# Building the self-looped adjacency on the Pool engine, and the constants set up for it

A Trainium2 kernel in raw Bass, reviewed for correctness before it was run.

## The reference

~~~python
import numpy as np
import jax
import jax.numpy as jnp
def _softmax(x, axis=-1):
    return jax.nn.softmax(x, axis=axis)
def _gelu(x):
    return jax.nn.gelu(x, approximate=True)
def _silu(x):
    return jax.nn.silu(x)
def _sigmoid(x):
    return jax.nn.sigmoid(x)
def _layernorm(x, axis=-1, eps=1e-05):
    m = jnp.mean(x, axis=axis, keepdims=True)
    v = jnp.var(x, axis=axis, keepdims=True)
    return (x - m) / jnp.sqrt(v + eps)
def _scatter_add(tgt, idx, src, axis=0):
    return tgt.at[idx].add(src)
def _segment_sum(src, seg, n):
    return jax.ops.segment_sum(src, seg, n)
kernel_name = 'mk_adj_preln_d4_adj_r2_9ab509'
def setup_inputs(seed: int=0):
    np.random.seed(seed)
    _w = jnp.asarray
    def _rec_inputs():
        import jax
        import jax.numpy as jnp
        _gk = jax.random.key(seed)
        x = 7.22e-05 + 1 * jax.random.normal(jax.random.fold_in(_gk, 1), (128, 128, 256), jnp.float32)
        _a = jax.random.bernoulli(jax.random.fold_in(_gk, 2), 0.125, (128, 128, 128))
        _a = jnp.logical_or(_a, jnp.swapaxes(_a, -1, -2))
        _a = jnp.logical_or(_a, jnp.eye(128, dtype=bool))
        _af = _a.astype(jnp.float32)
        _af = _af * jax.random.uniform(jax.random.fold_in(_gk, 3), (128, 128, 128), jnp.float32, 0.05, 1)
        adj = _af
        return (x, adj)
    x, adj = _rec_inputs()
    def _L0_gnn_setup():
        import jax, jax.numpy as jnp
        import numpy as np
        EPS_LN = 1e-05
        def hypergraph_conv(x, adj, W, b):
            N, C, _ = adj.shape
            H = (adj != 0).astype(x.dtype)
            w = adj.reshape(N, -1)[:, :C]
            xw = jnp.einsum('ncd,hd->nch', x, W)
            Dn = jnp.einsum('nce,ne->nc', H, w)
            Dn = jnp.where(Dn > 0, 1.0 / Dn, 0.0)
            Be = H.sum(axis=1)
            Be = jnp.where(Be > 0, 1.0 / Be, 0.0)
            m = Be[:, :, None] * jnp.einsum('nce,nch->neh', H, xw)
            out = Dn[:, :, None] * jnp.einsum('nce,neh->nch', H, m)
            return out + b
        def layer_norm(x, g, b):
            mu = jnp.mean(x, axis=-1, keepdims=True)
            var = jnp.var(x, axis=-1, keepdims=True)
            return (x - mu) * jax.lax.rsqrt(var + EPS_LN) * g + b
        key = jax.random.key(seed)
        ks = jax.random.split(key, 4)
        N, C, Din, Dh, Dout = (16, 512, 256, 512, 256)
        x = jax.random.normal(ks[0], (N, C, Din), dtype=jnp.float32)
        adj = jax.random.uniform(ks[1], (N, C, C), dtype=jnp.float32, minval=0.1, maxval=1.0)
        W1 = jax.random.normal(ks[2], (Dh, Din), dtype=jnp.float32) * (1.0 / np.sqrt(Din))
        b1 = jnp.zeros((Dh,), dtype=jnp.float32)
        gamma = jnp.ones((Dh,), dtype=jnp.float32)
        beta = jnp.zeros((Dh,), dtype=jnp.float32)
        W2 = jax.random.normal(ks[3], (Dout, Dh), dtype=jnp.float32) * (1.0 / np.sqrt(Dh))
        b2 = jnp.zeros((Dout,), dtype=jnp.float32)
        return {'x': x, 'adj': adj, 'W1': W1, 'b1': b1, 'gamma': gamma, 'beta': beta, 'W2': W2, 'b2': b2}
    _L0_gnn_all = _L0_gnn_setup()
    _L0_gnn_in = {k: v for k, v in _L0_gnn_all.items() if k in ('W1', 'b1', 'gamma', 'beta', 'W2', 'b2')}
    del _L0_gnn_all
    def _L1_gnn_setup():
        import jax, jax.numpy as jnp
        import numpy as np
        B, N, DIN, DOUT = (8, 1024, 256, 256)
        EDGE_P = 0.01
        def _gcn_norm(adj):
            A = (adj != 0).astype(adj.dtype)
            eye = jnp.eye(A.shape[-1], dtype=A.dtype)
            A = jnp.maximum(A, eye)
            deg = A.sum(axis=-1)
            dinv = jnp.where(deg > 0, jax.lax.rsqrt(deg), 0.0)
            return dinv[..., :, None] * A * dinv[..., None, :]
        key = jax.random.key(seed)
        k1, k2, k3, k4 = jax.random.split(key, 4)
        inputs = jax.random.normal(k1, (B, N, DIN), dtype=jnp.float32)
        adj = (jax.random.uniform(k2, (B, N, N)) < EDGE_P).astype(jnp.float32)
        W = jax.random.normal(k3, (DIN, DOUT), dtype=jnp.float32) / np.sqrt(DIN)
        b = jax.random.normal(k4, (DOUT,), dtype=jnp.float32) * 0.01
        return {'inputs': inputs, 'adj': adj, 'W': W, 'b': b}
    _L1_gnn_all = _L1_gnn_setup()
    _L1_gnn_in = {k: v for k, v in _L1_gnn_all.items() if k in ('W', 'b')}
    del _L1_gnn_all
    def _L2_gnn_setup():
        import jax, jax.numpy as jnp
        import numpy as np
        B, N, D_IN, D_OUT = (4, 2048, 256, 256)
        key = jax.random.key(seed)
        k1, k2, k3, k4 = jax.random.split(key, 4)
        x = jax.random.normal(k1, (B, N, D_IN), dtype=jnp.float32)
        A_shape = jax.random.uniform(k2, (B, N, N), dtype=jnp.float32)
        w = jax.random.normal(k3, (D_IN, D_OUT), dtype=jnp.float32)
        a = jax.random.normal(k4, (D_OUT,), dtype=jnp.float32)
        return {'x': x, 'A_shape': A_shape, 'w': w, 'a': a}
    _L2_gnn_all = _L2_gnn_setup()
    _L2_gnn_in = {k: v for k, v in _L2_gnn_all.items() if k in ('w', 'a')}
    del _L2_gnn_all
    def _L3_gnn_setup():
        import jax, jax.numpy as jnp
        import numpy as np
        B, N, F_IN, F_HID, F_OUT = (32, 512, 256, 256, 256)
        def _gcn_layer(x, adj, W, b):
            support = jnp.einsum('bnf,fh->bnh', x, W)
            return jnp.einsum('bnm,bmh->bnh', adj, support) + b
        key = jax.random.key(seed)
        ks = jax.random.split(key, 8)
        def xavier(k, fan_in, fan_out):
            bound = float(np.sqrt(6.0 / (fan_in + fan_out)))
            return jax.random.uniform(k, (fan_in, fan_out), jnp.float32, -bound, bound)
        return {'batch_graph': jax.random.normal(ks[0], (B, N, F_IN), jnp.float32), 'adj': jax.random.uniform(ks[1], (B, N, N), jnp.float32), 'W1': xavier(ks[2], F_IN, F_HID), 'b1': jnp.zeros((F_HID,), jnp.float32), 'W2': xavier(ks[3], F_HID, F_HID), 'b2': jnp.zeros((F_HID,), jnp.float32), 'W3': xavier(ks[4], F_HID, F_OUT), 'b3': jnp.zeros((F_OUT,), jnp.float32)}
    _L3_gnn_all = _L3_gnn_setup()
    _L3_gnn_in = {k: v for k, v in _L3_gnn_all.items() if k in ('W1', 'b1', 'W2', 'b2', 'W3', 'b3')}
    del _L3_gnn_all
    return {'x': x, 'adj': adj, 'L0_gnn_W1': _L0_gnn_in['W1'], 'L0_gnn_b1': _L0_gnn_in['b1'], 'L0_gnn_gamma': _L0_gnn_in['gamma'], 'L0_gnn_beta': _L0_gnn_in['beta'], 'L0_gnn_W2': _L0_gnn_in['W2'], 'L0_gnn_b2': _L0_gnn_in['b2'], 'L1_gnn_W': _L1_gnn_in['W'], 'L1_gnn_b': _L1_gnn_in['b'], 'L2_gnn_w': _L2_gnn_in['w'], 'L2_gnn_a': _L2_gnn_in['a'], 'L3_gnn_W1': _L3_gnn_in['W1'], 'L3_gnn_b1': _L3_gnn_in['b1'], 'L3_gnn_W2': _L3_gnn_in['W2'], 'L3_gnn_b2': _L3_gnn_in['b2'], 'L3_gnn_W3': _L3_gnn_in['W3'], 'L3_gnn_b3': _L3_gnn_in['b3']}
def reference(x, adj, L0_gnn_W1, L0_gnn_b1, L0_gnn_gamma, L0_gnn_beta, L0_gnn_W2, L0_gnn_b2, L1_gnn_W, L1_gnn_b, L2_gnn_w, L2_gnn_a, L3_gnn_W1, L3_gnn_b1, L3_gnn_W2, L3_gnn_b2, L3_gnn_W3, L3_gnn_b3):
    import jax
    import jax.numpy as jnp
    def _L0_gnn_ref(x, adj, W1, b1, gamma, beta, W2, b2):
        import jax, jax.numpy as jnp
        import numpy as np
        EPS_LN = 1e-05
        def hypergraph_conv(x, adj, W, b):
            N, C, _ = adj.shape
            H = (adj != 0).astype(x.dtype)
            w = adj.reshape(N, -1)[:, :C]
            xw = jnp.einsum('ncd,hd->nch', x, W)
            Dn = jnp.einsum('nce,ne->nc', H, w)
            Dn = jnp.where(Dn > 0, 1.0 / Dn, 0.0)
            Be = H.sum(axis=1)
            Be = jnp.where(Be > 0, 1.0 / Be, 0.0)
            m = Be[:, :, None] * jnp.einsum('nce,nch->neh', H, xw)
            out = Dn[:, :, None] * jnp.einsum('nce,neh->nch', H, m)
            return out + b
        def layer_norm(x, g, b):
            mu = jnp.mean(x, axis=-1, keepdims=True)
            var = jnp.var(x, axis=-1, keepdims=True)
            return (x - mu) * jax.lax.rsqrt(var + EPS_LN) * g + b
        h = jax.nn.relu(hypergraph_conv(x, adj, W1, b1))
        h = layer_norm(h, gamma, beta)
        y = hypergraph_conv(h, adj, W2, b2)
        return y + x
    def _L1_gnn_ref(inputs, adj, W, b):
        import jax, jax.numpy as jnp
        import numpy as np
        B, N, DIN, DOUT = (8, 1024, 256, 256)
        EDGE_P = 0.01
        def _gcn_norm(adj):
            A = (adj != 0).astype(adj.dtype)
            eye = jnp.eye(A.shape[-1], dtype=A.dtype)
            A = jnp.maximum(A, eye)
            deg = A.sum(axis=-1)
            dinv = jnp.where(deg > 0, jax.lax.rsqrt(deg), 0.0)
            return dinv[..., :, None] * A * dinv[..., None, :]
        norm = _gcn_norm(adj)
        h = jnp.einsum('bnf,fo->bno', inputs, W)
        agg = jnp.einsum('bnm,bmo->bno', norm, h)
        return jnp.tanh(agg + b)
    def _L2_gnn_ref(x, A_shape, w, a):
        import jax, jax.numpy as jnp
        import numpy as np
        B, N, D_IN, D_OUT = (4, 2048, 256, 256)
        y = x @ w
        s = y @ a
        A = s[..., :, None] + s[..., None, :]
        A = jnp.tanh(A / 8.0) * 8.0
        A = jnp.where(A >= 0, A, 0.1 * A)
        A = jnp.exp(A) * A_shape
        A = A / jnp.sum(A, axis=-1, keepdims=True)
        A = A * jnp.sum(A_shape, axis=-1, keepdims=True)
        out = A @ x @ w
        return out
    def _L3_gnn_ref(batch_graph, adj, W1, b1, W2, b2, W3, b3):
        import jax, jax.numpy as jnp
        import numpy as np
        B, N, F_IN, F_HID, F_OUT = (32, 512, 256, 256, 256)
        def _gcn_layer(x, adj, W, b):
            support = jnp.einsum('bnf,fh->bnh', x, W)
            return jnp.einsum('bnm,bmh->bnh', adj, support) + b
        x = jax.nn.relu(_gcn_layer(batch_graph, adj, W1, b1))
        x = jax.nn.relu(_gcn_layer(x, adj, W2, b2))
        out = _gcn_layer(x, adj, W3, b3)
        return out
    h = jnp.maximum(_layernorm(x, axis=-1), 0.0)
    x = x + _L0_gnn_ref(h, adj, L0_gnn_W1, L0_gnn_b1, L0_gnn_gamma, L0_gnn_beta, L0_gnn_W2, L0_gnn_b2)
    h = jnp.maximum(_layernorm(x, axis=-1), 0.0)
    x = x + _L1_gnn_ref(h, adj, L1_gnn_W, L1_gnn_b)
    h = jnp.maximum(_layernorm(x, axis=-1), 0.0)
    x = x + _L2_gnn_ref(h, adj, L2_gnn_w, L2_gnn_a)
    h = jnp.maximum(_layernorm(x, axis=-1), 0.0)
    x = x + _L3_gnn_ref(h, adj, L3_gnn_W1, L3_gnn_b1, L3_gnn_W2, L3_gnn_b2, L3_gnn_W3, L3_gnn_b3)
    return x
_drawn_inputs = setup_inputs
def setup_inputs(seed=0):
    import zlib
    import numpy as np
    out = dict(_drawn_inputs(seed))
    spreads = {'L0_gnn_b1': (0.0, 0.1),
     'L0_gnn_gamma': (1.0, 0.2),
     'L0_gnn_beta': (0.0, 0.1),
     'L0_gnn_b2': (0.0, 0.607),
     'L3_gnn_b1': (0.0, 0.8),
     'L3_gnn_b2': (0.0, 2.0),
     'L3_gnn_b3': (0.0, 2.0)}
    factors = {'L1_gnn_b': 63.917}
    for name, (base, spread) in spreads.items():
        noise = np.random.default_rng([zlib.crc32(name.encode()), seed]).standard_normal(out[name].shape)
        drawn = base * np.exp(spread * noise) if base else spread * noise
        out[name] = jnp.asarray(drawn.astype(out[name].dtype))
    for name, factor in factors.items():
        out[name] = (out[name] * factor).astype(out[name].dtype)
    return out
~~~

## The kernel before

This version passed the check below.

Parts that the change does not touch are left out, as marked.

~~~python
from contextlib import ExitStack
import concourse.bass as bass
from concourse import mybir
from concourse.alu_op_type import AluOpType as ALU
F32 = mybir.dt.float32
F32R = mybir.dt.float32r
ACT = mybir.ActivationFunctionType
P = 128
J = 2
STREAMS = ("A", "B", "C", "D")
LN_EPS = 1e-5
TINY = 1.1754944e-38
LEAK = 0.1
WARM = 18
ORDER = {
    "PE": (
         "G 0U 0W G shifts 0U G 0W 1U 0U 1W 0W 1U G 1W 2U 0U 2W 1U 0W 2U 1W 2W 1U 3S 1W 3U 2U 3W 2W 3S 2U 3U G 4U 2W 4W 3W "
         "5U 3S 5W 4U 3U 6U 4W 6W 0U 5U G 0W G 5W 3W 3S 6U 1U 6W 4U 1W 0U 3U 4W 0W 2U 5U 3W 2W 5W 1U 6U 1W 4U 6W",
         "0U 4W 3S 0W 5U 2U 3U 5W 2W 3W G 6U 1U 1W 4U 6W",
         "4W 0U 3S 5U 0W 3U 5W G 2U 3W 2W 6U 1U 6W 0U 4U 1W 4W 0W 5U 2U G 5W 3S 2W 6U 1U 6W 1W 0U 3U 0W 3S 2U 3W 2W 1U 3U "
         "1W 3W 4U 4W 2U 4U 2W 3S 5U 4W 3U 5W 5U 3W 3S 6U 5W 3U 6W 3W 4U 6U 4W 6W 4U 5U 4W 5W 5U 6U 5W 6W 6U 6W"),
    "ACT": (
         "B high G H0 0U B G 0W H0 B 0U R 0Z high high SH SH G H0 1U 0U 0W high high high high R SH R 0Z R B H0 1U G 0W 1W "
         "2U SH 0Z 0U 2W 1W 1U 2U 0W 2X 0Z 2W 2Y 1U 3T 3E 1W 2X 3U 2U 2Y 3T 2W 3E 1W B 3W 2U 3U G 4U 2X 2W SH 4W H0 2Y 5U "
         "3T 3E 3W B 5W 4U 2X 6U 3U H0 4W 2Y 0U B G 5U SH 0W G 5W 3T 3E 0Z 6U 3W 1U 4U H0 0U 3U 1W 4W 0W 2U 5U 0Z 2W 5W 1U "
         "6U",
         "3W 2X 4U 2Y 0U 3T 4W 3E 1W SH 5U 2U 0W 3U R B 5W 2W 0Z H0 1U G 6U",
         "3W 2X R R 4U R R 2Y SH 4W 3T 0U 3E 5U H0 1W B 0W 3U G 2U R 5W B 0Z SH 6U 2W 1U 3W 0U 4U 2X H0 2Y 4W 1W 5U 0W G "
         "2U 3T 3E 5W SH 0Z 6U 2W 1U 2X 0U 3U 2Y 1W 3T 0W 2U 3E 0Z 2W 1U 3U 3W 2X 4U 1W 3W 2U 2Y 4U 4W 3T 2W 3E 5U 4W 2X "
         "3U 5W 2Y 5U 3T 3E 6U 5W 3U 3W 4U 6U 3W 4W 4U 5U 4W 5W 5U 6U 5W 6U"),
    "DVE": (
         "T X XA spread T low DA 0U DB X scaled XA DC 0W DA T DB DD 0S DC X DD 0A XA T centred 0U X XA low 0W DA low DB 1U "
         "0U 0S DC low 0A DD low 1W 1S low 1A low 0W 1U DA 0S DB 0A DC 1W 1S DD 2U 1A 2W 0U 1U 2S 0W 2A 2U 0S 0A 1W 1S 2W "
         "1A 2S 1U 2A 3L 3E 3R 1W 3I 1S 3U 3J T 2U 1A 3W 3S 2W 3A X 3L 3E 3R 3I 3J 2S 2U 3U 2A DA 4U XA DB T DC 2W DD 4W "
         "3W 3S 3A X 2S 5U 2A 3L 3E 5W 3R 3I 3J 4U XA 6U 3U 4W T 6W 0U DA DB DC 5U DD 0W 0S 5W DA 0A DB 3W 3S DC 3A DD X "
         "3L 6U 3E 3R 3I 3J 1U 6W 4U XA 1W 1S 1A 0U 3U T 4W 0W 0S 2U 0A 5U 3W 3S 2W 3A 5W 2S 1U 2A 6U 1W 1S 4U 1A 6W 0U 4W",
         "X XA 3L 3E 3R 0W 5U 2U 0S 3U 3I 0A 3J 5W 2W 3W 3S 3A 2S 2A 1U DA DB 6U T DC 1W 4U 1S DD 1A 0U 4W 6W",
         "X XA 3L 0W 3R 3E 5U 3I 2U 0S 3U 5W 3J 0A 2W 3W 3S 2S 3A 2A T X 1U 6U DA DB DC DD 1W 1S 1A 4U 6W XA 4W 0U 3L 3E "
         "5U 3R 0W 3I 3J 0S 3U T 0A 5W DA DB 2U DC 3W 3S DD 2W 3A X 6U 1U 6W 2S 2A 0U 4U XA 1W 1S 4W 1A 0W 5U 0S DA 2U 5W "
         "DB 0A DC DD 3L 3R 2W 3I 3E 3J 6U 1U 2S 6W 2A 1W 1S 1A 0U 3U 0W 0S 2U 0A 3L 3W 3R 2W 3E 3I 3S 3J 3A 2S 1U 3U 2A "
         "1W 1S 3W 1A 3S 3A 4U 4W 2U 4U 2W 3L 2S 3R 2A 3E 4W 5U 3I 3J 5W 3U 3W 5U 3S 3L 3A 3E 3R 5W 3I 6U 3J 3U 6W 3W 3S "
         "4U 3A 6U 4W 6W 4U 5U 4W 5W 5U 6U 5W 6W 6U 6W"),
    "POOL": (
         "AT TB N0 AT TB DI N0 DI AT TB NZ N0 AT TB N0 RX RX RB RB RH NZ DI RX RH N1 RB DI RH NZ N1 RX 2A RB RH N2 NZ 2N "
         "2A N1 N2 2N AT N1 TB N3 2A X3 N2 N0 AT 2N 2A N3 TB N2 X3 DI N0 2N TB DI RX RB RH NZ N3 X3 N0 N1",
         "RX RB NZ 2A N3 N2 RH 2N DI AT N1 TB N0 X3",
         "AT RX RB NZ 2A RH N3 N2 AT X3 2N N1 N0 DI TB RX RB RH TB NZ AT DI N3 2A X3 N2 N0 2N RX N1 RB RH DI NZ 2A N2 2N "
         "N1 RX RB RH NZ 2A N3 X3 N2 N1 N3 2N X3 2A N2 2N N3 X3 N3 X3"),
    "SP": (
         "W W D D W F F F F D X X X W D X R R W D R T O W D X D T R O X T O X",
         "W R F D O X T",
         "F R T O T O O O O O W W W R R R R F F F F D D X X T T T T"),
}
def ordered(engine, groups):
    first, turn, last = ORDER[engine]
    first, turn, last = first.split(), turn.split(), last.split()
    turns = len(STREAMS) * groups - (first + last).count(turn[0])
    done = {}
    for step in first + turns * turn + last:
        n = done.get(step, 0)
        done[step] = n + 1
        yield STREAMS[n % len(STREAMS)], step, n // len(STREAMS)
def program(nc, xs, adj_t, adj_r, w1t, w2t, l1w, l2w, l2wt, l3w1, l3w2, l3w3, cols, b1, b2, l1b, l3b1, l3b2, l3b3, out):
    GROUPS = xs.shape[0]
    D = l1w.shape[2]
    DC = D // P
    DH = w1t.shape[2]
    HC = DH // P
    with ExitStack() as ctx:
        def sb(name, shape, dt=F32):
            return ctx.enter_context(nc.sbuf_tensor(name, shape, dt))
        sems = {}
        PER_STREAM = ("x_loaded", "tf_loaded", "t_loaded", "r_loaded", "first_row_loaded", "diagonal_loaded", "stored")
        def sem(name, s=""):
            key = f"{name}_{s}" if name in PER_STREAM else name
            if key not in sems:
                sems[key] = ctx.enter_context(nc.semaphore(key))
            return sems[key]
        WIDTH = {"0W": (DC, DH), "1W": (HC, D), "2W": (DC, D), "3W": (DC, D), "4W": (DC, D), "5W": (DC, D), "6W": (DC, D)}
        W_STEPS = tuple(WIDTH)
        U_STEPS = tuple(f"{i}U" for i in range(7))
        WHI = {step: sb(f"WHI{step}", [P, *shape], F32R) for step, shape in WIDTH.items()}
        WLO = {step: sb(f"WLO{step}", [P, *shape], F32R) for step, shape in WIDTH.items()}
        COLS = sb("COLS", [P, 2 * HC + DC])
        GAMMA, BETA, ACOL = COLS[:, 0:HC], COLS[:, HC:2 * HC], COLS[:, 2 * HC:]
        B1 = sb("B1", [P, DH])
        B2, L1B, L3B1, L3B2, L3B3 = (sb(n, [P, D]) for n in ("B2", "L1B", "L3B1", "L3B2", "L3B3"))
        BIAS = {"4W": L3B1, "5W": L3B2}
        BW = sb("BW", [P, D])
        WA = sb("WA", [P, D])
        SPREAD = sb("SPREAD", [P, HC + DC, P])
        IDENT = sb("IDENT", [P, P])
        OFFDIAG = sb("OFFDIAG", [P, P])
        ONES = sb("ONES", [P, P])
        MONE, MHALF, LEAST, EPS = (sb(n, [P, J]) for n in ("MONE", "MHALF", "LEAST", "EPS"))
        def per_stream(name, *shape, dt=F32):
            return {s: sb(f"{name}_{s}", [P, *shape], dt) for s in STREAMS}
        X = per_stream("X", J, D)
        T = per_stream("T", J, P)
        TF = per_stream("TF", J, P)
        R = per_stream("R", J, P)
        BHT = per_stream("BHT", J, P + 2)
        DIAG = per_stream("DIAG", J)
        HT = per_stream("HT", J, P)
        AT = per_stream("AT", J, P)
        G = per_stream("G", J, P + 2)
        GZ = per_stream("GZ", J, P)
        H = per_stream("H", J, D)
        H0 = per_stream("H0", J, D)
        UHI = per_stream("UHI", J * DH, dt=F32R)
        ULO = per_stream("ULO", J * DH, dt=F32R)
        Z = per_stream("Z", J, DH)
        RES = per_stream("RES", J, D)
        TMP = per_stream("TMP", J, D)
        AE = per_stream("AE", J, P)
        O = per_stream("O", J, D)
        BN = per_stream("BN", J, 6)
        MV = per_stream("MV", J, 2)
        LN = per_stream("LN", 4, J)
        VE, NMU, RSTD, NB = range(4)
        ST = per_stream("ST", 12, J)
        CNT, CNM, BE, DNM, DNI, DN, S2, DG1, DINV, S8, RSR, RSA = range(12)
        RR = per_stream("RR", J)
        JUNK = per_stream("JUNK", J, P)
        DNS, DGH = ({s: G[s][:, :, P + i] for s in STREAMS} for i in range(2))
        WIDE = [ctx.enter_context(nc.psum_tensor(f"WIDE{n}", [P, J, 512], F32)) for n in range(2)]
        BANK = [ctx.enter_context(nc.psum_tensor(f"BANK{n}", [P, 512], F32)) for n in range(4)]
        WIDE_STEPS = ("0W", "1U", "shifts")
        def banks_for(step):
            return WIDE if step in WIDE_STEPS else BANK
        TURN, LAST_USER, users = {}, {}, {True: [], False: []}
        for user in ordered("PE", GROUPS):
            alike, banks = users[user[1] in WIDE_STEPS], banks_for(user[1])
            TURN[user] = len(alike) % len(banks)
            if len(alike) >= len(banks):
                LAST_USER[user] = alike[-len(banks)]
            alike.append(user)
        def bank(s, step, k):
            return banks_for(step)[TURN[s, step, k]]
        SETUP = bank("A", "shifts", 0)
        W1, W2, W2G = sb("W1", [P, DC, DH]), sb("W2", [P, HC, D]), sb("W2G", [P, HC, D])
        L2WT = TMP["D"]
        RAW = {"0W": W1, "1W": W2, "2W": O["A"], "3W": O["B"], "4W": O["C"], "5W": O["D"], "6W": H["D"]}
        block = ctx.enter_context(nc.Block())
        def pair(a):
            return a.unsqueeze(1).to_broadcast([P, J, a.shape[-1]])
        def done_at(s, k):
            return len(STREAMS) * k + STREAMS.index(s) + 1
        def passed(s, k, per_pass=(1,)):
            return dict(dma=16 * (k + 1), v=[J * done_at(s, k) - J + j + 1 for j in range(J)],
                        **{f"n{m}": m * done_at(s, k) for m in per_pass})
        def run(engine, parts, per_pass=(1,)):
            for s, step, k in ordered(engine, GROUPS):
                parts[step](s, passed(s, k, per_pass), k)
        @block.sync
        def _(sp):
            def load_x(s, group, n):
                if n is not None:
                    sp.wait_ge(sem("rest_x"), n)
                sp.dma_start(X[s][:, :, :], xs[group, STREAMS.index(s)]).then_inc(sem("x_loaded", s), 16)
            def load_front(s, group, n):
                if n is not None:
                    sp.wait_ge(sem("ht_ready"), n)
                sp.dma_start(TF[s][:, :, :], adj_t[group, STREAMS.index(s)]).then_inc(sem("tf_loaded", s), 16)
            def load_first_row(s, group, n):
                if n is not None:
                    sp.wait_ge(sem("pG"), n)
                sp.dma_start(BHT[s][:, :, P:P + 1], adj_t[group, STREAMS.index(s), :, :, 0:1], allow_slow_non_contiguous=True)\
                    .then_inc(sem("first_row_loaded", s), 16)
            def load_diagonal(s, group, n):
                if n is not None:
                    sp.wait_ge(sem("deg_ready"), n)
                rows = adj_r[group, STREAMS.index(s)]
                diagonal = bass.AP(rows.tensor, rows.offset, [[J * P + 1, P], [P, J], [1, 1]])
                sp.dma_start(DIAG[s][:, :].unsqueeze(2), diagonal, allow_slow_non_contiguous=True)\
                    .then_inc(sem("diagonal_loaded", s), 16)
            def load_r(s, group, n):
                if n is not None:
                    sp.wait_ge(sem("rr_ready"), n)
                sp.dma_start(R[s][:, :, :], adj_r[group, STREAMS.index(s)]).then_inc(sem("r_loaded", s), 16)
            def load_t(s, group, n):
                if n is not None:
                    sp.wait_ge(sem("p6U"), n)
                sp.dma_start(T[s][:, :, :], adj_t[group, STREAMS.index(s)]).then_inc(sem("t_loaded", s), 16)
            def load(s):
                for part in (load_front, load_x, load_first_row, load_diagonal):
                    part(s, 0, None)
            def load_rest(s):
                for part in (load_r, load_t):
                    part(s, 0, None)
            def store(s, group, n):
                sp.wait_ge(sem("c6W"), n)
                sp.dma_start(out[group, STREAMS.index(s)], O[s][:, :, :]).then_inc(sem("stored", s), 16)
            load("A")
            sp.dma_start(W1[:, :, :], w1t).then_inc(sem("w1_loaded"), 16)
            sp.dma_start(COLS[:, :], cols).then_inc(sem("cols_loaded"), 16)
            load("B")
            sp.dma_start(W2[:, :, :], w2t).then_inc(sem("w2_loaded"), 16)
            sp.dma_start(L2WT[:, :, :], l2wt).then_inc(sem("l2wt_loaded"), 16)
            sp.dma_start(B1[:, :], b1.partition_broadcast(P)).then_inc(sem("b1_loaded"), 16)
            load("C")
            sp.dma_start(B2[:, :], b2.partition_broadcast(P)).then_inc(sem("b2_loaded"), 16)
            load("D")
# ... lines 204 to 219 left out
        def _(pe):
            def shifts(s, c, k):
# ... lines 222 to 231 left out
                for m in range(HC):
                    last = nc.tensor.matmul(SETUP[:, 1, 0:D], ONES[:, :], W2G[:, m, :], start=(m == 0), stop=(m == HC - 1))
                last.then_inc(sem("shift_products"), 1)
            FREED = {"G": "cG", "3S": "sums_done", **{step: f"l{step}" for step in U_STEPS}, **{step: f"c{step}" for step in W_STEPS},
                     "4W": "b4W", "5W": "b5W", "shifts": "w2c_ready"}
            FREED_BY = {"c0W": J, "l1U": J, "c1W": J, "c2W": J, "c3W": J}
# ... lines 238 to 241 left out
            def incidences(s, c, k):
# ... lines 243 to 245 left out
                for j in range(J):
                    last = nc.tensor.matmul(bank(s, "G", k)[:, j * (P + 2):(j + 1) * (P + 2)], HT[s][:, j, :], BHT[s][:, j, :],
                                            start=True, stop=True)
                last.then_inc(sem("pG"), 1)
# ... lines 250 to 301 left out
            def spread_scores(s, c, k):
                pe.wait_ge(sem("s8_ready"), c["n1"])
                bank_free(s, "3S", k)
                for j in range(J):
                    last = nc.tensor.transpose(bank(s, "3S", k)[:, j * P:(j + 1) * P], ST[s][:, S8, j:j + 1].to_broadcast([P, P]),
                                               IDENT[:, :])
                last.then_inc(sem("p3S"), 1)
            pe.wait_ge(sem("ones_ready"), 1)
            for _ in range(WARM):
                nc.tensor.matmul(SETUP[:, 0, 0:P], ONES[:, :], ONES[:, :], start=True, stop=True)
            parts = {
                "shifts": shifts, "G": incidences, "1U": unit_hidden, "3S": spread_scores,
                "0U": unit("0U", H0, lambda s, j: G[s][:, j, 0:P], "cG", rows="h0_ready"),
                "2U": unit("2U", H, lambda s, j: AT[s][:, j, :], "at_ready", rows="h1_ready"),
                "3U": unit("3U", H, lambda s, j: AE[s][:, j, :], "ae_ready"),
                "4U": unit("4U", H, lambda s, j: T[s][:, j, :], rows="h3_ready"),
# ... lines 318 to 322 left out
        def _(act):
            LOADED = {"0W": "w1_loaded", **{step: f"raw_loaded_{step}" for step in W_STEPS[2:]}}
# ... lines 325 to 343 left out
            def by_members(s, c, k):
                act.wait_ge(sem("be_ready"), c["n1"])
                for j in range(J):
                    last = nc.scalar.activation(BHT[s][:, j, 0:P], HT[s][:, j, :], ACT.Copy, scale=ST[s][:, BE, j:j + 1])
                last.then_inc(sem("bht_ready"), 1)
            def take_g(s, c, k):
# ... lines 350 to 410 left out
        def _(dve):
            def low_weights(s, c, k):
# ... lines 413 to 415 left out
                nc.vector.tensor_tensor(WLO[step][:, :, :], RAW[step][:, :, :], WHI[step][:, :, :].bitcast(F32),
                                        ALU.subtract).then_inc(sem("weights_split"), 1)
            def spread_columns(s, c, k):
                dve.wait_ge(sem("cols_loaded"), 16)
                for m in range(HC):
                    nc.vector.tensor_scalar(SPREAD[:, m, :], ONES[:, :], BETA[:, m:m + 1], None, ALU.mult)
                for m in range(DC):
                    last = nc.vector.tensor_scalar(SPREAD[:, HC + m, :], ONES[:, :], ACOL[:, m:m + 1], None, ALU.mult)
                last.then_inc(sem("spread_ready"), 1)
            def scaled_weights(s, c, k):
                dve.wait_ge(sem("w2_loaded"), 16)
                for m in range(HC):
                    last = nc.vector.tensor_scalar(W2G[:, m, :], W2[:, m, :], GAMMA[:, m:m + 1], None, ALU.mult)
                last.then_inc(sem("w2g_ready"), 1)
            def centred_weights(s, c, k):
# ... lines 431 to 433 left out
                for m in range(HC):
                    last = nc.vector.scalar_tensor_tensor(W2[:, m, :], SETUP[:, 1, 0:D], -1.0 / DH, W2G[:, m, :], ALU.mult, ALU.add)
                last.then_inc(sem("w2c_ready"), 1)
            def stats(src, tag, ready=None):
# ... lines 438 to 454 left out
            def members(s, c, k):
                dve.wait_ge(sem("tf_loaded", s), c["dma"])
                for j in range(J):
                    last = nc.vector.tensor_scalar(HT[s][:, j, :], TF[s][:, j, :], 0.0, 0.0, ALU.not_equal, ALU.add,
                                                   accum_out=ST[s][:, CNT, j:j + 1])
                last.then_inc(sem("ht_ready"), 1)
            def degrees(s, c, k):
                dve.wait_ge(sem("diagonal_loaded", s), c["dma"])
                dve.wait_ge(sem("cG"), c["n1"])
                nc.vector.tensor_scalar(ST[s][:, DNM, :], DNS[s], TINY, None, ALU.max).then_inc(sem("dnm"), 1)
                nc.vector.scalar_tensor_tensor(ST[s][:, DG1, :], DIAG[s][:, :], 0.0, DGH[s], ALU.is_equal, ALU.add)\
                    .then_inc(sem("deg_ready"), 1)
            def degrees_inverse(s, c, k):
                dve.wait_ge(sem("dnm"), c["n1"])
                nc.vector.reciprocal(ST[s][:, DNI, :], ST[s][:, DNM, :]).then_inc(sem("dni"), 1)
            def degrees_positive(s, c, k):
                dve.wait_ge(sem("dni"), c["n1"])
                nc.vector.scalar_tensor_tensor(ST[s][:, DN, :], DNS[s], 0.0, ST[s][:, DNI, :], ALU.is_gt, ALU.mult)\
                    .then_inc(sem("dn_ready"), 1)
            def shift_scale(s, c, k):
                dve.wait_ge(sem("dn_ready"), c["n1"])
                nc.vector.tensor_tensor(ST[s][:, S2, :], ST[s][:, DN, :], DGH[s], ALU.mult).then_inc(sem("s2_ready"), 1)
            def low(step):
                def f(s, c, k):
                    dve.wait_ge(sem(f"c{step}"), c["n1"])
                    nc.vector.tensor_tensor(ULO[s][:, 0:J * D], bank(s, step, k)[:, :], UHI[s][:, 0:J * D].bitcast(F32),
                                            ALU.subtract).then_inc(sem(f"l{step}"), 1)
                return f
            def low_hidden(s, c, k):
                for j in range(J):
                    dve.wait_ge(sem("c1U"), c["v"][j])
                    half = slice(j * DH, (j + 1) * DH)
                    nc.vector.tensor_tensor(ULO[s][:, half], bank(s, "1U", k)[:, j, :], UHI[s][:, half].bitcast(F32),
                                            ALU.subtract).then_inc(sem("l1U"), 1)
            def hidden(s, c, k):
                if k == 0:
                    dve.wait_ge(sem("b1_loaded"), 16)
                dve.wait_ge(sem("dn_ready"), c["n1"])
                for j in range(J):
                    dve.wait_ge(sem("p0W"), c["v"][j])
                    nc.vector.scalar_tensor_tensor(Z[s][:, j, :], bank(s, "0W", k)[:, j, :], ST[s][:, DN, j:j + 1], B1[:, :],
                                                   ALU.mult, ALU.add).then_inc(sem("c0W"), 1)
            def conv_out(s, c, k):
                dve.wait_ge(sem("rest_ready"), c["n1"])
                dve.wait_ge(sem("p1W"), c["n1"])
                for j in range(J):
                    nc.vector.scalar_tensor_tensor(RES[s][:, j, :], bank(s, "1W", k)[:, j * D:(j + 1) * D],
                                                   ST[s][:, DN, j:j + 1], RES[s][:, j, :], ALU.mult, ALU.add)\
                        .then_inc(sem("c1W"), 1)
            def gcn_out(s, c, k):
                if k == 0:
                    dve.wait_ge(sem("bias_loaded"), 4 * 16)
                dve.wait_ge(sem("dinv"), c["n1"])
                dve.wait_ge(sem("p2W"), c["n1"])
                for j in range(J):
                    nc.vector.scalar_tensor_tensor(TMP[s][:, j, :], bank(s, "2W", k)[:, j * D:(j + 1) * D],
                                                   ST[s][:, DINV, j:j + 1], L1B[:, :], ALU.mult, ALU.add)\
                        .then_inc(sem("c2W"), 1)
            def biased(step):
                def f(s, c, k):
                    dve.wait_ge(sem(f"p{step}"), c["n1"])
                    rows = bank(s, step, k)[:, :].rearrange("p (j d) -> p j d", j=J)
                    nc.vector.tensor_tensor(H[s][:, :, :], rows, pair(BIAS[step][:, :]), ALU.add).then_inc(sem(f"b{step}"), 1)
                return f
            def leak(s, c, k):
                dve.wait_ge(sem("both_exp"), c["n1"])
                to = bank(s, "3S", k)[:, 0:J * P]
                nc.vector.tensor_tensor(to, to, AE[s][:, :, :], ALU.max).then_inc(sem("e_ready"), 1)
            def attend(s, c, k):
                dve.wait_ge(sem("t_loaded", s), c["dma"])
                dve.wait_ge(sem("e_ready"), c["n1"])
                nc.vector.tensor_tensor(AE[s][:, :, :], bank(s, "3S", k)[:, 0:J * P], T[s][:, :, :],
                                        ALU.mult).then_inc(sem("ae_ready"), 1)
            def attention_sums(s, c, k):
                dve.wait_ge(sem("e_ready"), c["n1"])
                for j in range(J):
                    last = nc.vector.scalar_tensor_tensor(Z[s][:, j, 0:P], bank(s, "3S", k)[:, j * P:(j + 1) * P], 1.0,
                                                          R[s][:, j, :], ALU.mult, ALU.mult, accum_out=ST[s][:, RSA, j:j + 1])
                last.then_inc(sem("sums_done"), 1)
            def sums_inverse(s, c, k):
                dve.wait_ge(sem("sums_done"), c["n1"])
                nc.vector.reciprocal(ST[s][:, RSA, :], ST[s][:, RSA, :]).then_inc(sem("rsa_inverse"), 1)
            def sums_ratio(s, c, k):
                dve.wait_ge(sem("rsr_ready"), c["n1"])
                dve.wait_ge(sem("rsa_inverse"), c["n1"])
                nc.vector.tensor_tensor(RR[s][:, :], ST[s][:, RSA, :], ST[s][:, RSR, :], ALU.mult).then_inc(sem("rr_ready"), 1)
            def attention_out(s, c, k):
                dve.wait_ge(sem("rr_ready"), c["n1"])
                dve.wait_ge(sem("p3W"), c["n1"])
                for j in range(J):
                    nc.vector.scalar_tensor_tensor(RES[s][:, j, :], bank(s, "3W", k)[:, j * D:(j + 1) * D],
                                                   RR[s][:, j:j + 1], RES[s][:, j, :], ALU.mult, ALU.add)\
                        .then_inc(sem("c3W"), 1)
            def last_out(s, c, k):
                dve.wait_ge(sem("stored", s), c["dma"])
                dve.wait_ge(sem("x3b_ready"), c["n1"])
                dve.wait_ge(sem("p6W"), c["n1"])
                nc.vector.tensor_tensor(O[s][:, :, :], bank(s, "6W", k)[:, :], RES[s][:, :, :], ALU.add).then_inc(sem("c6W"), 1)
            parts = {"low": low_weights, "spread": spread_columns, "scaled": scaled_weights, "centred": centred_weights,
                     "X": stats(X, "0"), "XA": aggregate("0"), "T": members,
                     "DA": degrees, "DB": degrees_inverse, "DC": degrees_positive, "DD": shift_scale, "0W": hidden,
                     "0S": stats(Z, "z", "hidden_ready"), "0A": aggregate("z"), "1W": conv_out, "1S": stats(RES, "1", "c1W"),
                     "1A": aggregate("1"), "2W": gcn_out, "2S": stats(RES, "2", "x2_ready"), "2A": aggregate("2"),
                     "3L": leak, "3E": attend, "3R": attention_sums,
                     "3I": sums_inverse, "3J": sums_ratio, "3W": attention_out, "3S": stats(RES, "3", "c3W"),
                     "3A": aggregate("3"), "4W": biased("4W"), "5W": biased("5W"), "6W": last_out, **{step: low(step) for step in U_STEPS}, "1U": low_hidden}
            dve.wait_ge(sem("ones_ready"), 1)
            run("DVE", parts)
        @block.gpsimd
        def _(pool):
            for s in STREAMS:
                nc.gpsimd.memset(BHT[s][:, :, P + 1], 1.0)
            nc.gpsimd.memset(ONES[:, :], 1.0).then_inc(sem("ones_ready"), 1)
            nc.gpsimd.memset(EPS[:, :], LN_EPS)
            for s in STREAMS:
                nc.gpsimd.memset(LN[s][:, :, :], 0.0).then_inc(sem("stored", s), 16)
            nc.gpsimd.memset(MONE[:, :], -1.0)
            nc.gpsimd.memset(LEAST[:, :], TINY)
            nc.gpsimd.memset(MHALF[:, :], -0.5).then_inc(sem("mhalf_ready"), 1)
            nc.gpsimd.memset(IDENT[:, :], 0.0).then_inc(sem("zeros_ready"), 1)
            pool.wait_ge(sem("zeros_ready"), 1)
            nc.gpsimd.affine_select(out=IDENT[:, :], in_=IDENT[:, :], compare_op=ALU.not_equal, fill=1.0, base=0,
                                    pattern=[[-1, P]], channel_multiplier=1).then_inc(sem("ident_ready"), 1)
            pool.wait_ge(sem("ident_ready"), 1)
            nc.gpsimd.tensor_tensor(OFFDIAG[:, :], ONES[:, :], IDENT[:, :], ALU.subtract).then_inc(sem("offdiag_ready"), 1)
            pool.wait_ge(sem("mhalf_ready"), 1)
            pool.wait_ge(sem("offdiag_ready"), 1)
            def norm(tag, scale=None):
                def f(s, c, k):
                    ve, nmu, rstd, nb = (LN[s][:, i, :] for i in (VE, NMU, RSTD, NB))
                    if scale is not None:
                        pool.wait_ge(sem("dinv"), c["n1"])
                    pool.wait_ge(sem("mv" + tag), c["n4"])
                    nc.gpsimd.tensor_tensor(ve, MV[s][:, :, 1], EPS[:, :], ALU.add).then_inc(sem("ve" + tag), 1)
                    if tag != "z":
                        nc.gpsimd.tensor_tensor(nmu, MV[s][:, :, 0], MONE[:, :], ALU.mult)
                    pool.wait_ge(sem("ve" + tag), c["n1"])
                    nc.gpsimd.tensor_tensor(rstd, ve, MHALF[:, :], ALU.pow)\
                        .then_inc(sem("lnz_ready" if tag == "z" else "rstd" + tag), 1)
                    if tag == "z":
                        return
                    pool.wait_ge(sem("rstd" + tag), c["n1"])
                    if scale is not None:
                        nc.gpsimd.tensor_tensor(rstd, rstd, ST[s][:, scale, :], ALU.mult).then_inc(sem("rstd_scaled"), 1)
                        pool.wait_ge(sem("rstd_scaled"), c["n1"])
                    nc.gpsimd.tensor_tensor(nb, nmu, rstd, ALU.mult).then_inc(sem(f"ln{tag}_ready"), 1)
                return f
            def with_loops(s, c, k):
                pool.wait_ge(sem("ht_ready"), c["n1"])
                nc.gpsimd.tensor_tensor(AT[s][:, :, :], HT[s][:, :, :], pair(OFFDIAG[:, :]), ALU.mult)\
                    .then_inc(sem("at_offdiag"), 1)
                pool.wait_ge(sem("at_offdiag"), c["n1"])
                nc.gpsimd.tensor_tensor(AT[s][:, :, :], AT[s][:, :, :], pair(IDENT[:, :]), ALU.add).then_inc(sem("at_ready"), 1)
            def members_share(s, c, k):
                pool.wait_ge(sem("ht_ready"), c["n1"])
                nc.gpsimd.tensor_tensor(ST[s][:, CNM, :], ST[s][:, CNT, :], LEAST[:, :], ALU.add).then_inc(sem("cnm"), 1)
                pool.wait_ge(sem("cnm"), c["n1"])
                nc.gpsimd.tensor_tensor(ST[s][:, BE, :], ST[s][:, CNM, :], MONE[:, :], ALU.pow).then_inc(sem("be_ready"), 1)
            def gcn_degrees(s, c, k):
                pool.wait_ge(sem("deg_ready"), c["n1"])
                nc.gpsimd.tensor_tensor(ST[s][:, DINV, :], ST[s][:, DG1, :], MHALF[:, :], ALU.pow).then_inc(sem("dinv"), 1)
            def rest_x(s, c, k):
                pool.wait_ge(sem("x_loaded", s), c["dma"])
                pool.wait_ge(sem("stored", s), c["dma"])
                pool.wait_ge(sem("shift_ready"), c["n1"])
                nc.gpsimd.tensor_tensor(RES[s][:, :, :], TMP[s][:, :, :], X[s][:, :, :], ALU.add).then_inc(sem("rest_x"), 1)
            def rest_b2(s, c, k):
                if k == 0:
                    pool.wait_ge(sem("b2_loaded"), 16)
                pool.wait_ge(sem("rest_x"), c["n1"])
                nc.gpsimd.tensor_tensor(RES[s][:, :, :], RES[s][:, :, :], pair(B2[:, :]), ALU.add).then_inc(sem("rest_b2"), 1)
            def rest_h(s, c, k):
                pool.wait_ge(sem("h0_ready"), c["v"][J - 1])
                pool.wait_ge(sem("rest_b2"), c["n1"])
                nc.gpsimd.tensor_tensor(RES[s][:, :, :], RES[s][:, :, :], H0[s][:, :, :], ALU.add).then_inc(sem("rest_ready"), 1)
            def gcn_add(s, c, k):
                for j in range(J):
                    pool.wait_ge(sem("tanh_ready"), c["v"][j])
                    nc.gpsimd.tensor_tensor(RES[s][:, j, :], RES[s][:, j, :], TMP[s][:, j, :], ALU.add)\
                        .then_inc(sem("x2_ready"), 1)
            def weighted(s, c, k):
                if k == 0:
                    pool.wait_ge(sem("w2c_ready"), 1)
                pool.wait_ge(sem("h2_ready"), c["v"][J - 1])
                nc.gpsimd.tensor_tensor(Z[s][:, :, 0:D], H[s][:, :, :], pair(WA[:, :]), ALU.mult)\
                    .then_inc(sem("weighted_ready"), 1)
            def last_bias(s, c, k):
                if k == 0:
                    pool.wait_ge(sem("bias_loaded"), 4 * 16)
                pool.wait_ge(sem("h3_ready"), c["v"][J - 1])
                nc.gpsimd.tensor_tensor(RES[s][:, :, :], RES[s][:, :, :], pair(L3B3[:, :]), ALU.add).then_inc(sem("x3b_ready"), 1)
            parts = {"N0": norm("0"), "TB": members_share, "AT": with_loops, "DI": gcn_degrees, "RX": rest_x, "RB": rest_b2, "RH": rest_h,
                     "NZ": norm("z"), "N1": norm("1", DINV), "2A": gcn_add, "N2": norm("2"), "2N": weighted, "N3": norm("3"),
                     "X3": last_bias}
            run("POOL", parts, per_pass=(1, 4))
def kernel(x, adj, L0_gnn_W1, L0_gnn_b1, L0_gnn_gamma, L0_gnn_beta, L0_gnn_W2, L0_gnn_b2, L1_gnn_W, L1_gnn_b,
           L2_gnn_w, L2_gnn_a, L3_gnn_W1, L3_gnn_b1, L3_gnn_W2, L3_gnn_b2, L3_gnn_W3, L3_gnn_b3):
    import numpy as np
    import concourse.bacc as bacc
    from concourse.bass_utils import run_bass_kernel_spmd as launch
    x, adj = np.asarray(x), np.asarray(adj)
    n, c, d = x.shape
    g = n // (len(STREAMS) * J)
    def grouped(a):
        return a.reshape(g, len(STREAMS), J, a.shape[1], a.shape[2]).transpose(0, 1, 3, 2, 4)
    def chunked(w):
        w = np.asarray(w)
        return w.reshape(-1, P, w.shape[1]).transpose(1, 0, 2)
    def column(v):
        return np.asarray(v).reshape(-1, P).T
    arrays = {
        "xs": grouped(x), "adj_t": grouped(adj.transpose(0, 2, 1)), "adj_r": grouped(adj),
        "w1t": chunked(np.asarray(L0_gnn_W1).T), "w2t": chunked(np.asarray(L0_gnn_W2).T), "l1w": chunked(L1_gnn_W),
        "l2w": chunked(L2_gnn_w), "l2wt": chunked(np.asarray(L2_gnn_w).T), "l3w1": chunked(L3_gnn_W1),
        "l3w2": chunked(L3_gnn_W2), "l3w3": chunked(L3_gnn_W3),
        "cols": np.concatenate([column(L0_gnn_gamma), column(L0_gnn_beta), column(L2_gnn_a)], axis=1),
        "b1": L0_gnn_b1, "b2": L0_gnn_b2, "l1b": L1_gnn_b, "l3b1": L3_gnn_b1, "l3b2": L3_gnn_b2, "l3b3": L3_gnn_b3}
    arrays = {k: np.ascontiguousarray(np.asarray(a)) for k, a in arrays.items()}
    nc = bacc.Bacc("TRN2", target_bir_lowering=False, num_devices=1)
    args = {k: nc.dram_tensor(f"in_{k}", a.shape, mybir.dt.from_np(a.dtype), kind="ExternalInput").ap()
            for k, a in arrays.items()}
    out = nc.dram_tensor("out_rows", arrays["xs"].shape, F32, kind="ExternalOutput").ap()
    program(nc, **args, out=out)
    r = launch(nc, [{f"in_{k}": a for k, a in arrays.items()}], core_ids=[0])
    rows = r.results[0]["out_rows"]
    return rows.transpose(0, 1, 3, 2, 4).reshape(n, c, d)
~~~

## The change

The GCN layer needs the membership mask with its diagonal forced to one. The earlier version multiplied `HT` by an off-diagonal mask and then added the identity, two dependent Pool passes with a semaphore wait between them. This version writes `AT` from `HT` directly with one `affine_select` per graph of the pair, which keeps off-diagonal entries and fills 1.0 where the partition index equals the column index. The `OFFDIAG` constant, its setup instruction and two semaphores are no longer needed and are removed.

~~~diff
--- before.py
+++ after.py
@@ -89,9 +89,8 @@
         BW = sb("BW", [P, D])
         WA = sb("WA", [P, D])
         SPREAD = sb("SPREAD", [P, HC + DC, P])
         IDENT = sb("IDENT", [P, P])
-        OFFDIAG = sb("OFFDIAG", [P, P])
         ONES = sb("ONES", [P, P])
         MONE, MHALF, LEAST, EPS = (sb(n, [P, J]) for n in ("MONE", "MHALF", "LEAST", "EPS"))
         def per_stream(name, *shape, dt=F32):
             return {s: sb(f"{name}_{s}", [P, *shape], dt) for s in STREAMS}
@@ -574,12 +573,10 @@
             nc.gpsimd.memset(IDENT[:, :], 0.0).then_inc(sem("zeros_ready"), 1)
             pool.wait_ge(sem("zeros_ready"), 1)
             nc.gpsimd.affine_select(out=IDENT[:, :], in_=IDENT[:, :], compare_op=ALU.not_equal, fill=1.0, base=0,
                                     pattern=[[-1, P]], channel_multiplier=1).then_inc(sem("ident_ready"), 1)
+            pool.wait_ge(sem("mhalf_ready"), 1)
             pool.wait_ge(sem("ident_ready"), 1)
-            nc.gpsimd.tensor_tensor(OFFDIAG[:, :], ONES[:, :], IDENT[:, :], ALU.subtract).then_inc(sem("offdiag_ready"), 1)
-            pool.wait_ge(sem("mhalf_ready"), 1)
-            pool.wait_ge(sem("offdiag_ready"), 1)
             def norm(tag, scale=None):
                 def f(s, c, k):
                     ve, nmu, rstd, nb = (LN[s][:, i, :] for i in (VE, NMU, RSTD, NB))
                     if scale is not None:
@@ -600,12 +597,12 @@
                     nc.gpsimd.tensor_tensor(nb, nmu, rstd, ALU.mult).then_inc(sem(f"ln{tag}_ready"), 1)
                 return f
             def with_loops(s, c, k):
                 pool.wait_ge(sem("ht_ready"), c["n1"])
-                nc.gpsimd.tensor_tensor(AT[s][:, :, :], HT[s][:, :, :], pair(OFFDIAG[:, :]), ALU.mult)\
-                    .then_inc(sem("at_offdiag"), 1)
-                pool.wait_ge(sem("at_offdiag"), c["n1"])
-                nc.gpsimd.tensor_tensor(AT[s][:, :, :], AT[s][:, :, :], pair(IDENT[:, :]), ALU.add).then_inc(sem("at_ready"), 1)
+                for j in range(J):
+                    last = nc.gpsimd.affine_select(out=AT[s][:, j, :], in_=HT[s][:, j, :], compare_op=ALU.not_equal, fill=1.0, base=0,
+                                                   pattern=[[-1, P]], channel_multiplier=1)
+                last.then_inc(sem("at_ready"), 1)
             def members_share(s, c, k):
                 pool.wait_ge(sem("ht_ready"), c["n1"])
                 nc.gpsimd.tensor_tensor(ST[s][:, CNM, :], ST[s][:, CNT, :], LEAST[:, :], ALU.add).then_inc(sem("cnm"), 1)
                 pool.wait_ge(sem("cnm"), c["n1"])
~~~

## The check

The check is the build for the chip, then a run in the instruction-level simulator with its race detector on. The run must end, and the outputs must be finite and agree with the reference within bounds. The ways it can end:

A. it passes
B. a data race: two accesses to the same memory (SBUF, PSUM or DRAM) that nothing orders, a PSUM bank conflict among them
C. a semaphore race: a wait that different increments can meet, or an increment or clear that is not ordered with a wait and can change what the wait sees
D. deadlock or hang: instructions wait on each other for ever, whether the build finds the cycle, the simulator stops, or the run times out
E. NaN or inf turns up in an output or on the way
F. wrong values: finite, but they differ from the reference by more than the check allows
G. a read of memory that was never written or still holds another tile's data, or an access out of bounds
H. the build refuses the kernel: no space, an operand or instruction that the hardware rules do not allow, or a check of the builder such as low-precision accumulation
I. the chip stops the program with an error

## The review, before the run

**Values.** The new call uses `base=0`, `pattern=[[-1, P]]`, `channel_multiplier=1` and `ALU.not_equal`, so the tested expression is p − i. It is nonzero off the diagonal, where `HT[s][:, j, :]` is kept, and zero on it, where `fill=1.0` is written. These are the arguments that already build `IDENT` from zeros, so the polarity is proven by the version that passed. `HT` is 0 or 1, so the old `HT * OFFDIAG + IDENT` and the new result are identical bit for bit. This matches `jnp.maximum(A, eye)`.

**Shapes and operands.** `AT[s][:, j, :]` and `HT[s][:, j, :]` are both [128, 128] F32 in SBUF, and the pattern count is P = 128. The two calls, j = 0 and 1, cover all of `AT[s]`. Output and input are different tensors, and neither is in PSUM. Nothing is left unwritten.

**Read of `HT`.** The wait `pool.wait_ge(sem("ht_ready"), c["n1"])` stays in front of both calls. `members` increments `ht_ready` on its last j, once per stream and group. Pool waits for 4k + stream + 1, as before.

**`at_ready` count.** There was one increment per (s, k) and there is still one, on the j = 1 call. With 16 groups and 4 streams this makes 64 increments from a single engine, against the unchanged `at_ready` argument of `unit("2U", ...)`.

**Does that increment cover j = 0?** It does if Pool completions are taken in order. The passing version already relied on this: `MONE` and `LEAST` have no increment and are covered by `mhalf_ready`. `nmu` has none either and is covered by the wait on `rstd`.

**The removed same-engine wait.** `at_offdiag` ordered a read and write of `AT` after the first write of `AT`. The new calls write disjoint halves and neither reads `AT`, so nothing remains for it to order. The Trainium skill's GPSIMD Engine Reference warns that consecutive Pool instructions are no barrier between the Q7 cores. No new instruction reads what its Pool predecessor wrote.

**Later Pool steps.** Any that leaned on that wait would now be exposed. `TB` has `cnm`. `norm` has `ve`, `rstd` and `rstd_scaled`. `RB` waits on `rest_x` and `RH` on `rest_b2`. Each self-dependency has its own wait.

**Reuse of `AT[s]` and `HT[s]`.** Pool's next write of `AT[s]` waits for the next `ht_ready`. DVE reaches that `T` only after `low("2U")` of the previous group has waited for `c2U`, which follows the PE's reads of `AT`. DVE's rewrite of `HT[s]` follows Pool's read by the chain `at_ready`, 2U, `c2U`, DVE. The fifth `T` in DVE's list stands after the first `2U`. These chains are the ones the old version used.

**Setup.** Pool still waits for `mhalf_ready` and `ident_ready` before any step; only the order of the two waits changed. `mhalf_ready` is incremented after `EPS`, `LN`, `MONE` and `LEAST` were issued, so the constants and the zeroed `LN` stay covered. The PE's `spread_scores` reads `IDENT`. Every Pool increment in the main loop still comes after the wait on `ident_ready`, so the ordering through `at_ready` and 2U survives.

**Deadlock.** No visible code waits on `at_offdiag` or `offdiag_ready` any longer, and the static `ORDER` lists are untouched. Two waits are removed and none is added.

**Build.** SBUF use falls by 512 bytes per partition, and two semaphores are freed. `affine_select` with these arguments already built.

**Least trusted place.** The omitted PE and ACT lines could still wait on a removed semaphore. Both names belong to Pool's private chain, and PE needs `at_ready` and `IDENT`, so this is unlikely. Second is the uncounted j = 0 call, closed above by the `MONE`, `LEAST` and `nmu` precedents.

Chances: A 94%, B 2%, C 0.5%, D 1%, E 0.3%, F 0.7%, G 0.3%, H 1%, I 0.2%.

Forecast: A.

## The result

The version passed the check. It also gave the right result on a Trainium2 chip.

## An earlier try

An earlier version of this change was refused by the build:

~~~text
AssertionError: tensor_tensor on nc.gpsimd: max with in0 dt.float32, in1 dt.float32 and out dt.float32 has no Pool-engine datapath: with a floating-point out the Pool engine runs only pow, or add, subtract and mult on floating-point inputs (neuron-cc: NCC_IBIR766 "the Pool engine only supports pow/add/subtract/mult for float TensorTensor", or NCC_IXCG966 / NCC_IXCG083 when in0 is a 32- or 64-bit integer); use nc.vector.tensor_tensor
  line 562, in program: @block.gpsimd
  line 643, in _: run("POOL", parts, per_pass=(1, 4))
  line 153, in run: parts[step](s, passed(s, k, per_pass), k)
  line 601, in with_loops: nc.gpsimd.tensor_tensor(AT[s][:, :, :], HT[s][:, :, :], pair(IDENT[:, :]), ALU.max).then_inc(sem("at_ready"), 1)
~~~

From that version to this one:

~~~diff
--- before.py
+++ after.py
@@ -592,19 +592,22 @@
                         return
                     pool.wait_ge(sem("rstd" + tag), c["n1"])
                     if scale is not None:
                         nc.gpsimd.tensor_tensor(rstd, rstd, ST[s][:, scale, :], ALU.mult).then_inc(sem("rstd_scaled"), 1)
                         pool.wait_ge(sem("rstd_scaled"), c["n1"])
                     nc.gpsimd.tensor_tensor(nb, nmu, rstd, ALU.mult).then_inc(sem(f"ln{tag}_ready"), 1)
                 return f
             def with_loops(s, c, k):
                 pool.wait_ge(sem("ht_ready"), c["n1"])
-                nc.gpsimd.tensor_tensor(AT[s][:, :, :], HT[s][:, :, :], pair(IDENT[:, :]), ALU.max).then_inc(sem("at_ready"), 1)
+                for j in range(J):
+                    last = nc.gpsimd.affine_select(out=AT[s][:, j, :], in_=HT[s][:, j, :], compare_op=ALU.not_equal, fill=1.0, base=0,
+                                                   pattern=[[-1, P]], channel_multiplier=1)
+                last.then_inc(sem("at_ready"), 1)
             def members_share(s, c, k):
                 pool.wait_ge(sem("ht_ready"), c["n1"])
                 nc.gpsimd.tensor_tensor(ST[s][:, CNM, :], ST[s][:, CNT, :], LEAST[:, :], ALU.add).then_inc(sem("cnm"), 1)
                 pool.wait_ge(sem("cnm"), c["n1"])
                 nc.gpsimd.tensor_tensor(ST[s][:, BE, :], ST[s][:, CNM, :], MONE[:, :], ALU.pow).then_inc(sem("be_ready"), 1)
             def gcn_degrees(s, c, k):
                 pool.wait_ge(sem("deg_ready"), c["n1"])
                 nc.gpsimd.tensor_tensor(ST[s][:, DINV, :], ST[s][:, DG1, :], MHALF[:, :], ALU.pow).then_inc(sem("dinv"), 1)
             def rest_x(s, c, k):
~~~

## Which parts matter

Each of these was run through the same check:

- the change without its part at lines 93 to 93 (from `OFFDIAG = sb("OFFDIAG", [P, P])`) of the kernel before: passed the check

## Why

**The diagonal.** The new call tests p − i with `compare_op=ALU.not_equal, fill=1.0, base=0` and `pattern=[[-1, P]], channel_multiplier=1`. Off the diagonal the entry of `HT` is kept; on it 1.0 is written. The same arguments build `IDENT` from zeros in the version that passed. `HT` holds only 0 and 1, so `HT * OFFDIAG + IDENT` and the new result have the same values. With `base=1` the filled entries would move one place off the diagonal and add false edges (not run).

**What the inputs exercise.** `setup_inputs` joins `adj` with `jnp.eye` and scales by a uniform draw of at least 0.05. Every diagonal entry is therefore nonzero and `HT` already has ones there. On these inputs `AT` equals `HT`, and a plain copy would give the same numbers (not run). The right output shows no other disturbance that the check can see; the filling of a zero diagonal rests on `IDENT`, built by the same arguments.

**The operation.** The earlier try did the work in one `tensor_tensor` with `ALU.max`, and the build refused it: for a floating-point out "the Pool engine runs only pow, or add, subtract and mult on floating-point inputs". Values and ordering were not what stopped it. `affine_select` is another instruction, already used in this kernel, and the build took it here with a separate input and output.

**Two calls, one increment.** `last.then_inc(sem("at_ready"), 1)` fires once per stream and group: 4 × 16 = 64, matching `done_at`, which runs to 4 · 15 + 3 + 1 = 64. An increment on both calls would give 128. If 2U waits for `c["n1"]`, stream A's two calls would then meet stream B's first wait of 2 (not run; the body of `unit` is left out). The j = 0 call needs the later completion to cover it. The Trainium skill's "TensorE: Matmul & The Clock Gate" calls the Pool queue strict FIFO per Q7 core. A core thus takes its share of j = 0 first, and an instruction completes only when all eight cores have.

**The wait that went.** `at_offdiag` ordered Pool's second pass, which read `AT`, after the first. Now the calls write `AT[s][:, 0, :]` and `AT[s][:, 1, :]`, and both read only `HT[s]`. Had the second call read what the first wrote, the old wait would still have had something to order. With `out=HT[s][:, j, :]` the write could race with the other readers of `HT`, such as `incidences` and `by_members` (not run).

**The wait that stayed.** No visible Pool step reads `IDENT` any longer, yet `pool.wait_ge(sem("ident_ready"), 1)` still has a use. `spread_scores` on PE reads `IDENT`, and its visible waits are on `s8_ready` and the bank. In PE's list the first `2U` precedes the first `3S`, and `at_ready` comes after Pool's wait. Without that wait PE's read would rest on Pool's queue order alone, as it does for the j = 0 call, unless an omitted line waits too (not run).

**Reuse.** Pool overwrites `AT[s]` only after the next `ht_ready`. DVE raises it in `T`, after its earlier `low("2U")` waited on `c2U`. The fifth `T` follows the first `2U` in its list.

**What the runs decide.** The change passed the check and was right on the chip. With the `OFFDIAG` allocation kept it passed too, so freeing those 512 bytes per partition did not decide the outcome. Which of the other edits could be dropped alone was not run.

## On a chip

The chip run gave the right result, but one run is one timing: the order between Pool's uncounted j = 0 call and PE's read rests on the queue order that the skill pages give, and no stress run is shown. Neither run shows a graph with a zero on its diagonal, as the code of `setup_inputs` makes clear.

## The review in hindsight

The forecast was right. The deciding step was to ask of the removed wait what it had ordered: "The new calls write disjoint halves and neither reads `AT`, so nothing remains for it to order." The count of 64 increments and the note that Pool's main-loop increments still come after the `ident_ready` wait closed two other open places; the omitted PE and ACT lines could not be checked.

One gap is real. "Values" shows that the two formulas agree, but does not ask whether the inputs exercise the fill. The line `_a = jnp.logical_or(_a, jnp.eye(128, dtype=bool))` and the lower bound of 0.05 show that they do not, so a missing fill would have passed unseen (not run). That makes F less likely for this check, and makes the pass weaker evidence for the fill.

"`affine_select` with these arguments already built" was a sound reason for a low H. The operands did differ, since the earlier call worked in place on a whole tile, and only the build settled that. The refused `ALU.max` shows that H was where an attempt at this change did fail.

## What to carry to other kernels

When two dependent passes become independent calls, name the bytes that the removed wait ordered and check that no new call reads or overwrites what another writes, and that no later step leaned on that wait. Keep the waits that other engines lean on, even where the waiting engine no longer reads the buffer. Before choosing a Pool operation on floats, check that the engine has it: the build accepts only pow, add, subtract and mult for its float `tensor_tensor`. Ask also whether the test inputs reach the changed entries, because a pass says little about a fill that the data never needs.
